# A change to a kernel

A Trainium2 kernel in raw Bass. Each change is traced through the code before it is run; then its result is given, and at the end why.

## The kernel

This version passes the check below. Parts that the changes do not touch are left out, as marked.

~~~python
from contextlib import ExitStack
import concourse.bass as bass
from concourse import mybir
ALU = mybir.AluOpType
ACT = mybir.ActivationFunctionType
AX = mybir.AxisListType
F32 = mybir.dt.float32
BF16 = mybir.dt.bfloat16
I32 = mybir.dt.int32
P = 128
B, T, D = 32, 256, 256
NT = T // P
KD = D // P
LATENT = 64
def linear_attention(nc, res, ident, x_in, wthT, wphT, wgT, prefetch):
    L2 = 2 * LATENT
    with ExitStack() as ctx:
        def sb(name, shape, dt=F32):
            return ctx.enter_context(nc.sbuf_tensor("A_" + name, shape, dt))
        def psum(name, shape):
            return ctx.enter_context(nc.psum_tensor("A_" + name, shape, F32))
        def sem(name):
            return ctx.enter_context(nc.semaphore("A_" + name))
# ... lines 24 to 26 left out
        xT = sb("xT", [P, KD, T])
# ... lines 28 to 37 left out
        weights, x_loaded, xn_ready, xT_done, xT_ready, tp_done, tp_ready = map(
            sem, "weights x_loaded xn_ready xT_done xT_ready tp_done tp_ready".split())
        tT_done, tT_ready, u_done, u_ready, v_done, v_ready, out_done, out_added = map(
# ... lines 41 to 54 left out
        def _(pool):
            def copy_x(b, i):
                if i is not None:
                    pool.wait_ge(u_done, b - 1)
                nc.gpsimd.tensor_copy(xn[:, b % 2 if i is None else i], res[:, b]).then_inc(xn_ready, 1)
# ... lines 60 to 129 left out
        def _(act):
            def copy_x(b):
                act.wait_ge(xT_done, b + 1)
                nc.scalar.activation(xT[:], ps_xT[:], ACT.Copy).then_inc(xT_ready, 1)
            def copy_theta(b):
                act.wait_ge(tT_done, b + 1)
                act.wait_ge(out_done, b)
                nc.scalar.activation(thetaT[:], ps_tT[0:LATENT], ACT.Copy).then_inc(tT_ready, 1)
            def copy_u(b):
                act.wait_ge(u_done, b + 1)
                nc.scalar.activation(u[:], ps_u[:], ACT.Copy).then_inc(u_ready, 1)
            def copy_v(b):
                act.wait_ge(v_done, b + 1)
                nc.scalar.activation(v[:], ps_v[:], ACT.Copy, scale=D ** -0.5).then_inc(v_ready, 1)
# ... lines 144 to 153 left out
        def _(dve):
# ... lines 155 to 157 left out
            def add_out(b):
                dve.wait_ge(out_done, b + 1)
                nc.vector.tensor_tensor(res[:, b], res[:, b], ps_out[:], ALU.add).then_inc(out_added, 1)
            copy_tp(0, 0)
            copy_tp(1, 1)
            add_out(0)
            copy_tp(2, 0)
            with dve.Fori(1, B // 2 - 1) as j:
                for i in range(2):
                    add_out(j * 2 + (i - 1))
                    copy_tp(j * 2 + (i + 1), 1 - i)
            add_out(B - 3)
            copy_tp(B - 1, 1)
# ... lines 171 to 181 stand in the diff
    sp.dma_start(w["bo"][:], i["L0_xattn_bo"].rearrange("(a n) -> a n", a=1).partition_broadcast(P)).then_inc(w_loaded, 16)
def cross_attention(nc, res, ident, half, eps, ctxT, ctx_loaded, w, w_loaded):
# ... lines 184 to 226 stand in the diff
        @block.gpsimd
        def _(pool):
            def norm_scale(b):
                pool.wait_ge(aggr, b + 1)
                nc.gpsimd.tensor_tensor(veps[:], mv[:, :, 1], eps[:], ALU.add).then_inc(var_eps, 1)
                pool.wait_ge(var_eps, b + 1)
                nc.gpsimd.tensor_tensor(rstd[:], veps[:], half[:], ALU.pow).then_inc(rstd_ready, 1)
            def keep_residual(b):
                pool.wait_ge(xn_ready, b + 1)
# ... lines 236 to 444 stand in the diff
                for t in range(NT):
                    last = nc.vector.bn_stats(st[:, t], res[:, b, t])
                last.then_inc(stats, 1)
                dve.wait_ge(stats, b + 1)
                dve.sem_inc(stats_seen)
                for t in range(NT):
                    last = nc.vector.bn_aggr(mv[:, t], st[:, t])
                last.then_inc(aggr, 1)
            def norm_apply(b):
                dve.wait_ge(rstd_ready, b + 1)
                dve.wait_ge(xT_done, b)
                dve.wait_ge(resid_ready, b)
                for t in range(NT):
# ... lines 458 to 515 stand in the diff
    NB = NTOK // T
    with ExitStack() as ctx:
        def sb(name, shape, dt=F32):
            return ctx.enter_context(nc.sbuf_tensor("C_" + name, shape, dt))
        def psum(name, shape):
            return ctx.enter_context(nc.psum_tensor("C_" + name, shape, F32))
# ... lines 522 to 538 left out
        xT = sb("xT", [P, KD, NTOK])
# ... lines 540 to 545 left out
        def sem(name):
            return ctx.enter_context(nc.semaphore("C_" + name))
        in_loaded, gu_loaded0, gu_loaded1, dn_loaded0, dn_loaded1, step, stats, aggr, var_eps, rstd_ready, xn_ready = map(
            sem, "in_loaded gu_loaded0 gu_loaded1 dn_loaded0 dn_loaded1 step stats aggr var_eps rstd_ready xn_ready".split())
        xT_done, xT_ready, coef_ready, cT_done, cT_ready, bias_done, acc_init = map(
            sem, "xT_done xT_ready coef_ready cT_done cT_ready bias_done acc_init".split())
        h_done, h_read, sig_ready, inter_step, inter_ready, d_done, d_read = map(
            sem, "h_done h_read sig_ready inter_step inter_ready d_done d_read".split())
# ... lines 554 to 727 left out
def retention_weights(nc, ctx):
    shapes = {"wqk": [P, KD, 2 * D], "wvg": [P, KD, 2 * D], "wgt": [P, KD, RET_H], "wo": [P, KD, D], "upto": [P, P],
# ... lines 730 to 737 left out
def gated_retention(nc, res, ident, half, eps, w, w_loaded, prefetch):
    H, HD, U = RET_H, RET_D, RET_U
    HT = H // 2
    with ExitStack() as ctx:
        def sb(name, shape, dt=F32):
            return ctx.enter_context(nc.sbuf_tensor("D_" + name, shape, dt))
        def psum(name, shape):
            return ctx.enter_context(nc.psum_tensor("D_" + name, shape, F32))
        wqk, wvg, wgt, wo, upto, after, head_mask, block_mask, sel, nsel = (w[k] for k in (
# ... lines 747 to 763 left out
        xT = sb("xT", [P, KD, T])
# ... lines 765 to 783 left out
        kT = sb("kT", [P, NT, 2, P])
# ... lines 785 to 790 left out
        oT = sb("oT", [P, 2, T])
# ... lines 792 to 801 left out
        ps_s = psum("ps_s", [P, 2, 512])
# ... lines 803 to 808 left out
        set_ready, stats, seen, aggr, var_eps, rstd_ready, xn_ready, resid_ready = map(
            sem, "set_ready stats seen aggr var_eps rstd_ready xn_ready resid_ready".split())
        xT_done, qk_done, vg_done, z_done, bc_done, bcT_done, qkT_done, qdT_done = map(
            sem, "xT_done qk_done vg_done z_done bc_done bcT_done qkT_done qdT_done".split())
        e_done, s_done, st_done, av_done, o_done, yT_done, w_done = map(
            sem, "e_done s_done st_done av_done o_done yT_done w_done".split())
        xT_ready, qk_raw, vg_raw, ssq_ready, ze_ready, zl_ready, dec_ready, qkT_ready, qdT_ready = map(
            sem, "xT_ready qk_raw vg_raw ssq_ready ze_ready zl_ready dec_ready qkT_ready qdT_ready".split())
        exp_ready, oT_ready, osq_ready, o_ready, eg_ready, yT_ready, norm_step = map(
            sem, "exp_ready oT_ready osq_ready o_ready eg_ready yT_ready norm_step".split())
        z_step, z_ready, ld_ready, f_step, f_ready, qk_ready, v_ready, att_raw, state_ready, oss_ready = map(
            sem, "z_step z_ready ld_ready f_step f_ready qk_ready v_ready att_raw state_ready oss_ready".split())
        y_step, y_ready, sg_step, sg_ready, res_ready = map(sem, "y_step y_ready sg_step sg_ready res_ready".split())
# ... lines 822 to 855 left out
            def keep_residual(b):
                pool.wait_ge(xn_ready, b + 1)
                nc.gpsimd.tensor_copy(res[:, b], xn[:]).then_inc(resid_ready, 1)
# ... lines 859 to 1101 left out
            def exponential(b, n):
                act.wait_ge(e_done, b * U + n + 1)
                nc.scalar.activation(dexp[:, n % 2], ps_e[:].rearrange("p a n -> p (a n)"), ACT.Exp).then_inc(exp_ready, 1)
            def copy_x(b):
                act.wait_ge(xT_done, b + 1)
                nc.scalar.activation(xT[:].rearrange("p k t -> p (k t)"), ps_f[0][:], ACT.Copy).then_inc(xT_ready, 1)
# ... lines 1108 to 1138 left out
            def copy_oT(b):
                act.wait_ge(av_done, b * U + U)
                nc.scalar.activation(oT[:], ps_oT[:], ACT.Copy).then_inc(oT_ready, 1)
# ... lines 1142 to 1288 left out
            def add_out(b):
                dve.wait_ge(resid_ready, b + 1)
                dve.wait_ge(w_done, b + 1)
                nc.vector.tensor_tensor(res[:, b], res[:, b], ps_f[0][:].rearrange("p (t d) -> p t d", t=NT), ALU.add)\
                    .then_inc(res_ready, 1)
# ... lines 1294 to 1341 left out
    shapes = {"bq": [P, KD], "bk": [P, KD], "wqT": [P, KD, D], "wk": [P, D], "wv": [P, D], "bv": [S, D]}
# ... lines 1343 to 1351 left out
    S = w["bv"].shape[0]
    sp.dma_start(w["bv"][:], i["L1_xattn_bv"].rearrange("(a n) -> a n", a=1).partition_broadcast(S)).then_inc(w_loaded, 16)
def cross_attention_and_tokens(nc, res, ident, ctxT, w, w_loaded, logits, gammaT, betaT, gateT, x5_d, out):
    S = ctxT.shape[2]
# ... lines 1356 to 1359 left out
        def sb(name, shape, dt=F32):
            return ctx.enter_context(nc.sbuf_tensor("E_" + name, shape, dt))
        def psum(name, shape):
            return ctx.enter_context(nc.psum_tensor("E_" + name, shape, F32))
        def sem(name):
            return ctx.enter_context(nc.semaphore("E_" + name))
        wqT, wk, wv, bq, bk, bv = (w[k] for k in ("wqT", "wk", "wv", "bq", "bk", "bv"))
# ... lines 1367 to 1380 left out
        xT = sb("xT", [P, KD, T])
        ctx_cur = sb("ctx_cur", [P, S])
        kT = sb("kT", [P, KD, S])
# ... lines 1384 to 1386 left out
        prob = sb("prob", [P, NT, S])
        rsum = sb("rsum", [P, NT])
        rinv = sb("rinv", [P, NT])
        pT = sb("pT", [S, NT, P])
# ... lines 1391 to 1397 left out
        ps_s = psum("ps_s", [P, 512])
        ps_p = psum("ps_p", [P, 512])
# ... lines 1400 to 1403 left out
        set_ready, bias_ready, stats, seen, aggr, var_eps, rstd_ready, xn_ready, resid_ready, ctx_ready = map(
            sem, "set_ready bias_ready stats seen aggr var_eps rstd_ready xn_ready resid_ready ctx_ready".split())
        xT_done, k_done, kq_done, v_done, s_done, pT_done, o_done, nT_done, l_done = map(
            sem, "xT_done k_done kq_done v_done s_done pT_done o_done nT_done l_done".split())
        xT_ready, k_ready, kq_ready, v_ready, max_ready, exp_ready, pT_ready, inv_ready, res_ready = map(
            sem, "xT_ready k_ready kq_ready v_ready max_ready exp_ready pT_ready inv_ready res_ready".split())
# ... lines 1410 to 1433 left out
            def stage_context(b):
                pool.wait_ge(v_done, b)
                nc.gpsimd.tensor_copy(ctx_cur[:], ctxT[:, b]).then_inc(ctx_ready, 1)
            def norm_scale(n, lo, hi):
                pool.wait_ge(aggr, n + 1)
                nc.gpsimd.tensor_tensor(veps[:, lo:hi], mv[:, lo:hi, :, 1], eps[:, lo:hi], ALU.add).then_inc(var_eps, 1)
                pool.wait_ge(var_eps, n + 1)
                nc.gpsimd.tensor_tensor(rstd[:, lo:hi], veps[:, lo:hi], half[:, lo:hi], ALU.pow).then_inc(rstd_ready, 1)
# ... lines 1442 to 1453 left out
            def keep_residual(b):
                pool.wait_ge(xn_ready, b + 1)
                nc.gpsimd.tensor_copy(res[:, b], xn[:]).then_inc(resid_ready, 1)
# ... lines 1457 to 1484 left out
            def project_k(b):
                pe.wait_ge(ctx_ready, b + 1)
                for m in range(KD):
                    last = nc.tensor.matmul(k_out[:, m], wk[:, m * P:(m + 1) * P], ctx_cur[:], start=True, stop=True)
                last.then_inc(k_done, 1)
# ... lines 1490 to 1495 left out
            def project_v(b):
                pe.wait_ge(v_ready, b)
                nc.tensor.matmul(ps_v[0:S, 0:D], ctx_cur[:], wv[:], start=True, stop=True).then_inc(v_done, 1)
# ... lines 1499 to 1507 left out
            def transpose_probs(b):
                pe.wait_ge(exp_ready, b * NT + NT)
                for t in range(NT):
                    last = nc.tensor.transpose(ps_p[0:S, t * P:(t + 1) * P], prob[:, t], ident[:])
                last.then_inc(pT_done, 1)
# ... lines 1513 to 1560 left out
            def copy_x(b):
                act.wait_ge(xT_done, b + 1)
                nc.scalar.activation(xT[:], ps_x[:], ACT.Copy).then_inc(xT_ready, 1)
            def copy_k(b):
                act.wait_ge(k_done, b + 1)
                for m in range(KD):
                    last = nc.scalar.activation(kT[:, m], k_out[:, m], ACT.Identity, bias=bk[:, m:m + 1])
                last.then_inc(k_ready, 1)
# ... lines 1569 to 1571 left out
            def exponential(b):
                act.wait_ge(max_ready, b + 1)
                for t in range(NT):
                    nc.scalar.activation(prob[:, t], s_out[:, t], ACT.Exp, bias=nmx[:, t:t + 1],
                                         accum_out=rsum[:, t:t + 1]).then_inc(exp_ready, 1)
            def copy_pT(b):
                act.wait_ge(pT_done, b + 1)
                nc.scalar.activation(pT[:].rearrange("s t i -> s (t i)"), ps_p[0:S, 0:NT * P], ACT.Copy).then_inc(pT_ready, 1)
# ... lines 1580 to 1628 left out
            def copy_v(b):
                dve.wait_ge(v_done, b + 1)
                nc.vector.tensor_tensor(v[:], ps_v[0:S, 0:D], bv[:], ALU.add).then_inc(v_ready, 1)
# ... lines 1632 to 1689 left out
def route(nc, ones, logits, before, table, capacity, xg, prefetch):
# ... lines 1691 to 1694 left out
    with ExitStack() as ctx:
        def sb(name, shape, dt=F32):
            return ctx.enter_context(nc.sbuf_tensor("G_" + name, shape, dt))
# ... lines 1698 to 1705 left out
        first = sb("first", [P, NTILE])
# ... lines 1707 to 1710 left out
        prob = sb("prob", [P, NTILE])
# ... lines 1712 to 1723 left out
        head = sb("head", [P, 2, NTILE], BF16)
# ... lines 1725 to 1752 left out
        def _(pe):
# ... lines 1754 to 1756 left out
            def place(i, u, first=False, last=False):
                pe.wait_ge(match_ready, i + 1)
                for c in range(TI):
                    mm = nc.tensor.matmul(ps_place[:, c, 0:PARTS * E], match[:, u, c * P:(c + 1) * P], content[:, i],
# ... lines 1761 to 1837 left out
def moe_ffn(nc, ident, half, gammaT, betaT, table, x5_d, xg, wi, wo, w_in, wi_d, wo_d, out, capacity):
    E, _, I = wi_d.shape
# ... lines 1840 to 1842 left out
    rows = out.rearrange("b t d -> (b t) d")
    with ExitStack() as ctx:
        def sb(name, shape, dt=F32):
            return ctx.enter_context(nc.sbuf_tensor("H_" + name, shape, dt))
        def psum(name, shape):
            return ctx.enter_context(nc.psum_tensor("H_" + name, shape, F32))
        def sem(name):
# ... lines 1850 to 1865 left out
        stats, seen, aggr, var_eps, rstd_ready, ng_ready, xT_done, tok_ready, h_done, h_ready, d_done, sum_ready, fin_ready = map(
# ... lines 1867 to 1876 left out
        def _(pool):
            def norm_scale(n, eps):
# ... lines 1879 to 1987 left out
        def _(dve):
# ... lines 1989 to 2005 left out
            def after(e, u, n, first):
                for t in range(TI):
                    dve.wait_ge(d_done, e * TI + 2 * (t // 2) + 2)
                    nc.vector.scalar_tensor_tensor(xg[:, u, t], ps_d[t // 2][:, t % 2], slots[:, u, t, 1:2].bitcast(F32), xg[:, u, t],
                                                   ALU.mult, ALU.add).then_inc(sum_ready, 1)
                dve.wait_ge(sum_ready, e * TI + TI)
# ... lines 2012 to 2033 left out
def program(nc, i, out):
    with ExitStack() as ctx:
        res = ctx.enter_context(nc.sbuf_tensor("res", [P, B, NT, D], F32))
        ident = ctx.enter_context(nc.sbuf_tensor("ident", [P, P], F32))
        ones = ctx.enter_context(nc.sbuf_tensor("ones", [P, P], F32))
        half = ctx.enter_context(nc.sbuf_tensor("half", [P, NT], F32))
        eps = ctx.enter_context(nc.sbuf_tensor("eps", [P, NT], F32))
        ctxT = ctx.enter_context(nc.sbuf_tensor("ctxT", [P, B, i["ctxT"].shape[2]], F32))
        set_ready = ctx.enter_context(nc.semaphore("set_ready"))
        ctx_loaded = ctx.enter_context(nc.semaphore("ctx_loaded"))
        with nc.Block() as block:
            @block.gpsimd
            def _(pool):
                nc.gpsimd.memset(half[:], -0.5)
                nc.gpsimd.memset(eps[:], 1e-5)
                nc.gpsimd.memset(ones[:], 1.0).then_inc(set_ready, 1)
                pool.wait_ge(set_ready, 1)
# ... lines 2051 to 2057 stand in the diff
            linear_attention(nc, res, ident, i["x"], i["L0_attn_W_thetaT"], i["L0_attn_W_phiT"], i["L0_attn_W_gT"], prefetch_cross)
            cross_attention(nc, res, ident, half, eps, ctxT, ctx_loaded, w, w_loaded)
        NTOK, E = B * T, i["L1_ffn_wi"].shape[0]
        before = ctx.enter_context(nc.sbuf_tensor("before", [P, P], F32))
        gateT = ctx.enter_context(nc.sbuf_tensor("gateT", [P, KD, E], F32))
        gammaT = ctx.enter_context(nc.sbuf_tensor("gammaT", [P, KD], F32))
        betaT = ctx.enter_context(nc.sbuf_tensor("betaT", [P, KD], F32))
        table = ctx.enter_context(nc.sbuf_tensor("table", [P, E * CAPACITY // P, 2], I32))
        logits = ctx.enter_context(nc.sbuf_tensor("logits", [P, NTOK // P, E], F32))
        with ExitStack() as single:
# ... lines 2068 to 2077 left out
            with ExitStack() as retention:
                w, w_loaded = retention_weights(nc, retention)
# ... lines 2080 to 2087 left out
        I = wi_d.shape[2]
        xg = ctx.enter_context(nc.sbuf_tensor("xg", [P, 2, CAPACITY // P, D], F32))
        wi = ctx.enter_context(nc.sbuf_tensor("wi", [P, 2, KD, I], F32))
        wo = ctx.enter_context(nc.sbuf_tensor("wo", [P, 2, I // P, D], F32))
        w_in = [ctx.enter_context(nc.semaphore(f"w_in{u}")) for u in range(2)]
        def prefetch_experts(sp):
            for e in range(2):
                load_experts(sp, wi, wo, w_in, wi_d, wo_d, e, e)
        route(nc, ones, logits, before, table, CAPACITY, xg, prefetch_experts)
        moe_ffn(nc, ident, half, gammaT, betaT, table, x5_d, xg, wi, wo, w_in, wi_d, wo_d, out, CAPACITY)
CAPACITY = 512
def kernel(**inputs):
    import ml_dtypes
    import numpy as np
    import concourse.bacc as bacc
# ... lines 2103 to 2110 stand in the diff
        arrays[k] = given[k]
    w, bias = given["L0_ffn_gate_up_proj"], given["L0_ffn_gate_up_proj_bias"]
    arrays["L0_ffn_gate_up"] = np.concatenate([w[..., ::2], w[..., 1::2]], -1)
    arrays["L0_ffn_gate_up_bias"] = np.concatenate([bias[:, ::2], bias[:, 1::2]], -1).reshape(len(bias), -1, P).transpose(2, 0, 1)
    for k in ("L1_xattn_bq", "L1_xattn_Wk", "L1_xattn_bk", "L1_xattn_Wv", "L1_xattn_bv", "L1_ffn_ln_gamma", "L1_ffn_ln_beta",
              "L1_ffn_wi", "L1_ffn_wo"):
        arrays[k] = given[k]
    arrays["L1_xattn_WqT"], arrays["L1_ffn_gateT"] = given["L1_xattn_Wq"].T, given["L1_ffn_gate_weight"].T
    arrays["L1_attn_wqk"] = np.concatenate([given["L1_attn_Wq"], given["L1_attn_Wk"]], 1)
# ... lines 2120 to 2122 left out
    row, col = np.arange(P)[:, None], np.arange(P)[None, :]
# ... lines 2124 to 2132 left out
    arrays = {k: np.ascontiguousarray(a) for k, a in arrays.items()}
# ... lines 2134 to 2138 left out
~~~

## The check

Each version is built for the chip and then run in the instruction-level simulator with its race detector on. The run must end, and the outputs must be finite and agree with the reference within bounds. A version can fail by a data race, a semaphore race, a deadlock, NaN or inf, wrong values, a read of memory that it has not written, or a refusal by the build. The simulator fills memory that was never written with NaN and refuses most reads of bytes that still belong to an earlier tile. The race detector takes semaphore waits and drains, with what follows from them, as order. Queue order serves between TensorE's matmuls and transposes, except in the row-tile case below; on another engine it does not order a compute instruction's write after an earlier compute instruction's read, whatever the distance. It also counts as data races, when nothing orders them, two engines on one PSUM bank and 32-partition quadrant, reads included; two matmuls from different row tiles of one tiling mode into one bank and quadrant; and two Pool instructions in which different Q7 cores both read or both write the same 16 partitions, the cores being counted from each operand's start partition. A wait on an engine's compute instruction covers its earlier compute instructions. Most reads of SBUF or PSUM bytes last written under another tensor's name are refused, padding included.

## Change 1, to the kernel above

~~~diff
--- before.py
+++ after.py
@@ -171,11 +171,11 @@
             add_out(B - 2)
             add_out(B - 1)
 def cross_attention_weights(nc, ctx, inner):
-    shapes = {"wq": [P, KD, inner], "wk": [P, inner], "wv": [P, inner], "wo": [P, inner // P, D], "bo": [P, D]}
+    shapes = {"wqT": [P, inner // P, D], "wk": [P, inner], "wv": [P, inner], "wo": [P, inner // P, D], "bo": [P, D]}
     w = {k: ctx.enter_context(nc.sbuf_tensor("B_" + k, shape, F32)) for k, shape in shapes.items()}
     return w, ctx.enter_context(nc.semaphore("B_w_loaded"))
 def load_cross_attention_weights(sp, w, w_loaded, i):
-    sp.dma_start(w["wq"][:], i["L0_xattn_Wq"].rearrange("(k p) n -> p k n", p=P)).then_inc(w_loaded, 16)
+    sp.dma_start(w["wqT"][:], i["L0_xattn_WqT"].rearrange("(m p) n -> p m n", p=P)).then_inc(w_loaded, 16)
     sp.dma_start(w["wk"][:], i["L0_xattn_Wk"]).then_inc(w_loaded, 16)
     sp.dma_start(w["wv"][:], i["L0_xattn_Wv"]).then_inc(w_loaded, 16)
     sp.dma_start(w["wo"][:], i["L0_xattn_Wo"].rearrange("(k p) n -> p k n", p=P)).then_inc(w_loaded, 16)
@@ -184,43 +184,47 @@
     H, HD, S = 16, 64, ctxT.shape[2]
     INNER = H * HD
     MT = INNER // P
-    HU = 8
-    HB = 4
-    UNITS = [(g, t) for g in range(H // HU) for t in range(NT)]
-    U = len(UNITS)
+    Q = 4
+    HQ = H // Q
+    KB = 3
+    G = 32
+    U = T // (2 * G)
+    GROUPS = [range(0, 3), range(3, 6), range(6, 8)]
+    STEPS = [(k, g) for k in range(KD) for g in range(3)]
+    NA = len(STEPS)
     with ExitStack() as ctx:
         def sb(name, shape, dt=F32):
             return ctx.enter_context(nc.sbuf_tensor("B_" + name, shape, dt))
         def psum(name, shape):
             return ctx.enter_context(nc.psum_tensor("B_" + name, shape, F32))
-        wq, wk, wv, wo, bo = (w[k] for k in ("wq", "wk", "wv", "wo", "bo"))
+        wqT, wk, wv, wo, bo = (w[k] for k in ("wqT", "wk", "wv", "wo", "bo"))
         st = sb("st", [P, NT, 6])
         mv = sb("mv", [P, NT, 2])
         veps = sb("veps", [P, NT])
         rstd = sb("rstd", [P, NT])
         xn = sb("xn", [P, NT, D])
-        xT = sb("xT", [P, KD, T])
-        ctx_cur = sb("ctx_cur", [P, S])
-        qT = sb("qT", [P, MT, T])
-        kT = sb("kT", [P, MT, S])
-        v = sb("v", [S, INNER])
-        mx = sb("mx", [P, 2, HU])
-        prob = sb("prob", [P, 2, HU * S])
-        rsum = sb("rsum", [P, U, HU])
-        rinv = sb("rinv", [P, U, HU])
-        pT = sb("pT", [S, 2, HU, P])
+        xT = sb("xT", [P, 2, KD, T])
+        ctx_k = sb("ctx_k", [P, 2, S])
+        ctx_v = sb("ctx_v", [P, KB * G])
+        kT = sb("kT", [P, MT, 2, S])
+        xk = sb("xk", [P, 2, KD, H, S])
+        v = sb("v", [P, 2, KB, HQ, HD])
+        mx = sb("mx", [P, 2, 2 * HQ])
+        prob = sb("prob", [P, 2, 2, HQ, KB * G])
+        rsum = sb("rsum", [P, U, 2 * HQ])
+        rinv = sb("rinv", [P, U, 2 * HQ])
+        pT = sb("pT", [P, KB, HQ, T])
         oT = sb("oT", [P, MT, T])
         ps_s = [psum(f"ps_s{i}", [P, 2, 512]) for i in range(2)]
-        ps_p = [psum(f"ps_p{i}", [P, 512]) for i in range(2)]
-        ps_m = [psum(f"ps_m{i}", [P, 512]) for i in range(2)]
+        ps_m = psum("ps_m", [P, 4, 512])
         def sem(name):
             return ctx.enter_context(nc.semaphore("B_" + name))
-        stats, stats_seen, aggr, var_eps, rstd_ready, xn_ready, resid_ready, ctx_ready = map(
-            sem, "stats stats_seen aggr var_eps rstd_ready xn_ready resid_ready ctx_ready".split())
-        s_done, pT_done, av_done, q_done, k_done, v_done, xT_done, w_done = map(
-            sem, "s_done pT_done av_done q_done k_done v_done xT_done w_done".split())
-        exp_ready, pT_ready, oT_ready, q_ready, k_ready, v_ready, xT_ready = map(
-            sem, "exp_ready pT_ready oT_ready q_ready k_ready v_ready xT_ready".split())
+        stats, stats_seen, aggr, var_eps, rstd_ready, xn_ready, resid_ready, ctxk_ready, ctxv_ready, pads_ready, seen = map(
+            sem, "stats stats_seen aggr var_eps rstd_ready xn_ready resid_ready ctxk_ready ctxv_ready pads_ready seen".split())
+        s_done, av_done, xk_done, k_done, v_done, xT_done, w_done = map(
+            sem, "s_done av_done xk_done k_done v_done xT_done w_done".split())
+        exp_ready, pT_ready, oT_ready, xk_ready, k_ready, v_ready, xT_ready = map(
+            sem, "exp_ready pT_ready oT_ready xk_ready k_ready v_ready xT_ready".split())
         max_ready, sub_ready, sum_ready, inv_ready, prob_ready, res_ready = map(
             sem, "max_ready sub_ready sum_ready inv_ready prob_ready res_ready".split())
         block = ctx.enter_context(nc.Block())
@@ -236,209 +240,261 @@
                 for t in range(NT):
                     last = nc.gpsimd.tensor_tensor(res[:, b, t], xn[:, t], bo[:], ALU.add)
                 last.then_inc(resid_ready, 1)
-            def stage_context(b):
-                pool.wait_ge(v_done, b * 2)
-                nc.gpsimd.tensor_copy(ctx_cur[:], ctxT[:, b]).then_inc(ctx_ready, 1)
+            def stage_keys(j, b, first=False):
+                if not first:
+                    pool.wait_ge(k_done, j * 3)
+                    pool.sem_inc(seen)
+                nc.gpsimd.tensor_copy(ctx_k[:], ctxT[:, b:b + 2] if first else ctxT[:, bass.ds(b, 2)]).then_inc(ctxk_ready, 1)
+            def stage_values(b, first=False):
+                if not first:
+                    pool.wait_ge(v_done, b * 2)
+                    pool.sem_inc(seen)
+                nc.gpsimd.tensor_copy(ctx_v[:, 0:S], ctxT[:, b]).then_inc(ctxv_ready, 1)
+            def batch(b, first=False):
+                stage_values(b, first)
+                norm_scale(b)
+                keep_residual(b)
+            nc.gpsimd.memset(ctx_v[:], 0.0).then_inc(pads_ready, 1)
+            nc.gpsimd.memset(prob[:], 0.0).then_inc(pads_ready, 1)
             pool.wait_ge(w_loaded, 80)
             pool.wait_ge(ctx_loaded, 16)
-            with pool.Fori(0, B) as b:
-                stage_context(b)
-                norm_scale(b)
-                keep_residual(b)
+            pool.wait_ge(pads_ready, 2)
+            stage_keys(0, 0, first=True)
+            batch(0, first=True)
+            with pool.Fori(0, B // 2 - 1) as j:
+                stage_keys(j + 1, j * 2 + 2)
+                batch(j * 2 + 1)
+                batch(j * 2 + 2)
+            batch(B - 1)
         @block.tensor
         def _(pe):
-            def scores(b, n):
-                g, t = UNITS[n]
-                for h in range(HU):
-                    r = h % 2 * HD
-                    m = g * HU // 2 + h // 2
-                    last = nc.tensor.matmul(ps_s[n % 2][:, h % 2, h // 2 * S:(h // 2 + 1) * S],
-                                            qT[r:r + HD, m, t * P:(t + 1) * P], kT[r:r + HD, m],
-                                            start=True, stop=True)
-                last.then_inc(s_done, 1)
-            def transpose_probs(b, n):
-                pe.wait_ge(prob_ready, b * U + n + 1)
-                for h in range(HU):
-                    if h % HB == 0 and n % 2:
-                        pe.wait_ge(pT_ready, b * 2 * U + 2 * n + h // HB - 1)
-                    last = nc.tensor.transpose(ps_p[h // HB][0:S, h % HB * P:(h % HB + 1) * P],
-                                               prob[:, n % 2, h * S:(h + 1) * S], ident[:])
-                    if h % HB == HB - 1:
-                        last.then_inc(pT_done, 1)
-            def values(b, n, bank):
-                pe.wait_ge(pT_ready, b * 2 * U + 2 * n + 2)
-                for h in range(HU):
-                    head = UNITS[n][0] * HU + h
-                    r = h % 2 * HD
-                    last = nc.tensor.matmul(ps_m[bank][r:r + HD, h // 2 * P:(h // 2 + 1) * P], v[:, head * HD:(head + 1) * HD],
-                                            pT[:, n % 2, h % 2 * HB + h // 2], start=True, stop=True)
-                last.then_inc(av_done, 1)
             def transpose_x(b, bank):
                 pe.wait_ge(xn_ready, b + 1)
                 for k in range(KD):
                     for t in range(NT):
-                        last = nc.tensor.transpose(ps_m[bank][:, k * T + t * P:k * T + (t + 1) * P],
+                        last = nc.tensor.transpose(ps_m[:, bank, k * T + t * P:k * T + (t + 1) * P],
                                                    xn[:, t, k * P:(k + 1) * P], ident[:])
                 last.then_inc(xT_done, 1)
-            def project_q(b, c, bank):
-                for m in range(2):
+            def project_k(g, bank):
+                for i, m in enumerate(GROUPS[g]):
+                    last = nc.tensor.matmul(ps_m[:, bank, i * 2 * S:(i + 1) * 2 * S], wk[:, m * P:(m + 1) * P],
+                                            ctx_k[:].rearrange("p b s -> p (b s)"), start=True, stop=True)
+                last.then_inc(k_done, 1)
+            def fold_keys(n, banks):
+                k, g = STEPS[n]
+                for i, m in enumerate(GROUPS[g]):
+                    for c in range(2):
+                        rows = slice(c * HD, (c + 1) * HD)
+                        last = nc.tensor.matmul(ps_m[:, banks[c], i * 2 * S:(i + 1) * 2 * S], wqT[rows, m, k * P:(k + 1) * P],
+                                                kT[rows, m].rearrange("p b s -> p (b s)"), start=True, stop=True)
+                last.then_inc(xk_done, 1)
+            def project_v(kb, bank, col, last):
+                for q in range(Q):
+                    mm = nc.tensor.matmul(ps_m[q * G:(q + 1) * G, bank, col:col + HQ * HD], ctx_v[:, kb * G:(kb + 1) * G],
+                                          wv[:].rearrange("p (r q n) -> p q r n", r=2, q=Q)[:, q], start=True, stop=True)
+                if last:
+                    mm.then_inc(v_done, 1)
+            def project_values(b, bank0, bank1, free0, free1):
+                pe.wait_ge(ctxv_ready, b + 1)
+                free0()
+                project_v(0, bank0, 0, False)
+                project_v(1, bank0, HQ * HD, True)
+                free1()
+                project_v(2, bank1, 0, True)
+            def scores(u, par):
+                for g in range(2):
                     for k in range(KD):
-                        last = nc.tensor.matmul(ps_m[bank][:, m * T:(m + 1) * T], wq[:, k, (2 * c + m) * P:(2 * c + m + 1) * P],
-                                                xT[:, k], start=k == 0, stop=k == KD - 1)
-                last.then_inc(q_done, 1)
-            def project_k(b, c, bank):
-                for m in range(HB):
-                    last = nc.tensor.matmul(ps_m[bank][:, m * S:(m + 1) * S], wk[:, (HB * c + m) * P:(HB * c + m + 1) * P],
-                                            ctx_cur[:], start=True, stop=True)
-                last.then_inc(k_done, 1)
-            def project_v(b, c, bank):
-                nc.tensor.matmul(ps_m[bank][0:S], ctx_cur[:], wv[:, c * 512:(c + 1) * 512],
-                                 start=True, stop=True).then_inc(v_done, 1)
+                        for q in range(Q):
+                            last = nc.tensor.matmul(
+                                ps_s[u % 2][q * G:(q + 1) * G, g, 0:HQ * S], xT[:, par, k, (2 * u + g) * G:(2 * u + g + 1) * G],
+                                xk[:, par, k].rearrange("p (r q c) s -> p q r (c s)", r=2, q=Q)[:, q],
+                                start=k == 0, stop=k == KD - 1)
+                last.then_inc(s_done, 1)
+            def values(b, par):
+                pe.wait_ge(pT_ready, b * U + U)
+                pe.wait_ge(v_ready, b * 2 + 2)
+                for r in range(2):
+                    for kb in range(KB):
+                        for q in range(Q):
+                            rows = slice(q * G, (q + 1) * G)
+                            for c in range(2):
+                                last = nc.tensor.matmul(ps_m[c * HD:(c + 1) * HD, q, r * T:(r + 1) * T], v[rows, par, kb, 2 * r + c],
+                                                        pT[rows, kb, 2 * r + c], start=kb == 0, stop=kb == KB - 1)
+                last.then_inc(av_done, 1)
             def project_out(b, t, bank):
+                pe.wait_ge(oT_ready, b * 2 + 2)
                 for m in range(MT):
-                    last = nc.tensor.matmul(ps_m[bank][:, 0:D], oT[:, m, t * P:(t + 1) * P], wo[:, m],
+                    last = nc.tensor.matmul(ps_m[:, bank, 0:D], oT[:, m, t * P:(t + 1) * P], wo[:, m],
                                             start=m == 0, stop=m == MT - 1)
                 last.then_inc(w_done, 1)
-            def body(b, more):
+            def nothing():
+                pass
+            def even(b, j, prev, more):
                 nb = b + 1
-                transpose_probs(b, 0)
                 pe.wait_ge(sub_ready, b * U + 1)
-                scores(b, 2)
-                transpose_probs(b, 1)
+                scores(2, 0)
+                if prev:
+                    project_out(b - 1, 0, 0)
                 pe.wait_ge(sub_ready, b * U + 2)
-                scores(b, 3)
-                pe.wait_ge(res_ready, b * 2)
+                scores(3, 0)
+                if prev:
+                    project_out(b - 1, 1, 1)
+                transpose_x(nb, 2)
                 if more:
-                    pe.wait_ge(ctx_ready, nb + 1)
-                    project_k(nb, 0, 0)
-                    project_k(nb, 1, 1)
-                    pe.wait_ge(k_ready, b * 2 + 3)
-                values(b, 0, 0)
+                    pe.wait_ge(ctxk_ready, j + 2)
+                    project_k(0, 3)
+                project_values(nb, 0, 1, (lambda: pe.wait_ge(res_ready, b * 2 - 1)) if prev else nothing,
+                               (lambda: pe.wait_ge(res_ready, b * 2)) if prev else nothing)
+                pe.wait_ge(xT_ready, nb + 1)
                 if more:
-                    pe.wait_ge(k_ready, b * 2 + 4)
-                    transpose_x(nb, 1)
-                pe.wait_ge(oT_ready, b * U + 1)
-                values(b, 1, 0)
-                transpose_probs(b, 2)
+                    project_k(1, 2)
+                    pe.wait_ge(k_ready, j * 3 + 4)
+                    project_k(2, 3)
+                pe.wait_ge(sub_ready, b * U + 3)
+                scores(0, 1)
+                pe.wait_ge(sub_ready, b * U + 4)
+                scores(1, 1)
+                pe.wait_ge(v_ready, nb * 2 + 2)
                 if more:
-                    pe.wait_ge(xT_ready, b + 2)
-                    project_q(nb, 0, 1)
-                transpose_probs(b, 3)
-                pe.wait_ge(oT_ready, b * U + 2)
+                    pe.wait_ge(k_ready, j * 3 + 6)
+                values(b, 0)
+            def odd(b, j, more):
+                nb = b + 1
+                pe.wait_ge(sub_ready, b * U + 1)
+                scores(2, 1)
+                project_out(b - 1, 0, 0)
+                pe.wait_ge(sub_ready, b * U + 2)
+                scores(3, 1)
                 if more:
-                    project_q(nb, 1, 0)
-                    pe.wait_ge(q_ready, b * U + 5)
-                values(b, 2, 1)
+                    fold_keys(0, (2, 3))
+                project_out(b - 1, 1, 1)
                 if more:
-                    pe.wait_ge(q_ready, b * U + 6)
-                    project_q(nb, 2, 0)
-                pe.wait_ge(oT_ready, b * U + 3)
-                values(b, 3, 1)
-                if more:
-                    pe.wait_ge(q_ready, b * U + 7)
-                    project_q(nb, 3, 0)
-                pe.wait_ge(oT_ready, b * U + 4)
-                if more:
-                    project_v(nb, 0, 1)
-                    pe.wait_ge(q_ready, b * U + 8)
-                    project_v(nb, 1, 0)
+                    pe.wait_ge(xk_ready, j * NA + 7)
+                    fold_keys(1, (2, 3))
+                    pe.wait_ge(res_ready, b * 2 - 1)
+                    transpose_x(nb, 0)
+                    pe.wait_ge(xk_ready, j * NA + 8)
+                    fold_keys(2, (2, 3))
+                    project_values(nb, 1, 0, lambda: pe.wait_ge(res_ready, b * 2), lambda: pe.wait_ge(xT_ready, nb + 1))
+                    pe.wait_ge(xk_ready, j * NA + 9)
+                    fold_keys(3, (2, 3))
+                    pe.wait_ge(v_ready, nb * 2 + 2)
+                    fold_keys(4, (0, 1))
+                    pe.wait_ge(xk_ready, j * NA + 10)
+                    fold_keys(5, (2, 3))
                     pe.wait_ge(sub_ready, b * U + 3)
-                    scores(nb, 0)
-                    pe.wait_ge(v_ready, b * 2 + 3)
-                project_out(b, 0, 1)
-                if more:
+                    pe.wait_ge(xk_ready, j * NA + 12)
+                    scores(0, 0)
                     pe.wait_ge(sub_ready, b * U + 4)
-                    scores(nb, 1)
-                    pe.wait_ge(v_ready, b * 2 + 4)
-                project_out(b, 1, 0)
+                    scores(1, 0)
+                else:
+                    pe.wait_ge(res_ready, b * 2)
+                values(b, 1)
             pe.wait_ge(w_loaded, 80)
-            pe.wait_ge(ctx_ready, 1)
-            project_k(0, 0, 0)
-            project_k(0, 1, 1)
-            pe.wait_ge(k_ready, 2)
-            transpose_x(0, 1)
+            pe.wait_ge(ctxk_ready, 1)
+            for g in range(3):
+                project_k(g, g)
+            transpose_x(0, 3)
+            pe.wait_ge(k_ready, 3)
             pe.wait_ge(xT_ready, 1)
-            project_q(0, 0, 0)
-            project_q(0, 1, 1)
-            pe.wait_ge(q_ready, 2)
-            project_q(0, 2, 0)
-            project_q(0, 3, 1)
-            pe.wait_ge(q_ready, 4)
-            project_v(0, 0, 0)
-            project_v(0, 1, 1)
+            for n in range(NA):
+                if n >= 2:
+                    pe.wait_ge(xk_ready, n - 1)
+                fold_keys(n, (n % 2 * 2, n % 2 * 2 + 1))
+            project_values(0, 0, 1, lambda: pe.wait_ge(xk_ready, NA - 1), nothing)
+            pe.wait_ge(xk_ready, NA)
             scores(0, 0)
-            scores(0, 1)
+            scores(1, 0)
             pe.wait_ge(v_ready, 2)
-            with pe.Fori(0, B - 1) as b:
-                body(b, True)
-            body(B - 1, False)
+            even(0, 0, False, True)
+            odd(1, 0, True)
+            with pe.Fori(1, B // 2 - 1) as j:
+                even(j * 2, j, True, True)
+                odd(j * 2 + 1, j, True)
+            even(B - 2, B // 2 - 1, True, False)
+            odd(B - 1, B // 2 - 1, False)
+            project_out(B - 1, 0, 0)
+            project_out(B - 1, 1, 1)
         @block.scalar
         def _(act):
-            def copy_pT(b, n):
-                for i in range(2):
-                    act.wait_ge(pT_done, b * 2 * U + 2 * n + i + 1)
-                    nc.scalar.activation(pT[:, n % 2, i * HB:(i + 1) * HB], ps_p[i][0:S], ACT.Copy).then_inc(pT_ready, 1)
-            def exponential(b, n):
-                act.wait_ge(sub_ready, b * U + n + 1)
-                nc.scalar.activation(prob[:, n % 2], prob[:, n % 2], ACT.Exp, scale=HD ** -0.5).then_inc(exp_ready, 1)
-            def copy_k(b, c, bank):
-                act.wait_ge(k_done, b * 2 + c + 1)
-                nc.scalar.activation(kT[:, c * HB:(c + 1) * HB], ps_m[bank][:, 0:HB * S], ACT.Copy).then_inc(k_ready, 1)
-            def copy_x(b, bank):
+            def exponential(b, u):
+                p = prob[:, u % 2].rearrange("p g h k -> p (g h) k")[:, :, 0:S]
+                act.wait_ge(sub_ready, b * U + u + 1)
+                nc.scalar.activation(p, p, ACT.Exp, scale=HD ** -0.5).then_inc(exp_ready, 1)
+            def copy_k(j, g, bank):
+                ms = GROUPS[g]
+                act.wait_ge(k_done, j * 3 + (g + 1))
+                nc.scalar.activation(kT[:, ms[0]:ms[-1] + 1].rearrange("p m b s -> p (m b s)"), ps_m[:, bank, 0:len(ms) * 2 * S],
+                                     ACT.Copy).then_inc(k_ready, 1)
+            def copy_folded(j, n, banks):
+                k, g = STEPS[n]
+                ms = GROUPS[g]
+                act.wait_ge(xk_done, j * NA + (n + 1))
+                for c in range(2):
+                    last = nc.scalar.activation(xk[:, :, k].rearrange("p b (m c) s -> p c m b s", c=2)[:, c, ms[0]:ms[-1] + 1],
+                                                ps_m[:, banks[c], 0:len(ms) * 2 * S].rearrange("p (m b s) -> p m b s", b=2, s=S),
+                                                ACT.Copy)
+                last.then_inc(xk_ready, 1)
+            def copy_x(b, par, bank):
                 act.wait_ge(xT_done, b + 1)
-                nc.scalar.activation(xT[:], ps_m[bank][:], ACT.Copy).then_inc(xT_ready, 1)
-            def copy_q(b, c, bank):
-                act.wait_ge(q_done, b * 4 + c + 1)
-                nc.scalar.activation(qT[:, 2 * c:2 * c + 2], ps_m[bank][:], ACT.Copy).then_inc(q_ready, 1)
-            def copy_v(b, c, bank):
-                act.wait_ge(v_done, b * 2 + c + 1)
-                nc.scalar.activation(v[:, c * 512:(c + 1) * 512], ps_m[bank][0:S], ACT.Copy).then_inc(v_ready, 1)
-            def copy_oT(b, n, bank):
-                g, t = UNITS[n]
-                act.wait_ge(av_done, b * U + n + 1)
-                nc.scalar.activation(oT[:, g * 4:(g + 1) * 4, t * P:(t + 1) * P],
-                                     ps_m[bank][:].rearrange("p (c i) -> p c i", c=4), ACT.Copy).then_inc(oT_ready, 1)
-            def body(b, more):
+                nc.scalar.activation(xT[:, par].rearrange("p k t -> p (k t)"), ps_m[:, bank], ACT.Copy).then_inc(xT_ready, 1)
+            def copy_v(b, par, bank0, bank1):
+                act.wait_ge(v_done, b * 2 + 1)
+                nc.scalar.activation(v[:, par, 0:2].rearrange("p a h d -> p (a h d)"), ps_m[:, bank0], ACT.Copy).then_inc(v_ready, 1)
+                act.wait_ge(v_done, b * 2 + 2)
+                nc.scalar.activation(v[:, par, 2].rearrange("p h d -> p (h d)"), ps_m[:, bank1, 0:HQ * HD], ACT.Copy)\
+                    .then_inc(v_ready, 1)
+            def copy_oT(b):
+                act.wait_ge(av_done, b + 1)
+                for r in range(2):
+                    nc.scalar.activation(oT[:, 4 * r:4 * r + 4], ps_m[:, :, r * T:(r + 1) * T], ACT.Copy).then_inc(oT_ready, 1)
+            def even(b, j, prev, more):
                 nb = b + 1
-                copy_pT(b, 0)
-                copy_pT(b, 1)
+                if prev:
+                    copy_oT(b - 1)
+                exponential(b, 1)
+                exponential(b, 2)
+                exponential(b, 3)
+                copy_x(nb, 1, 2)
+                if more:
+                    copy_k(j + 1, 0, 3)
+                copy_v(nb, 1, 0, 1)
+                if more:
+                    copy_k(j + 1, 1, 2)
+                    copy_k(j + 1, 2, 3)
+                exponential(nb, 0)
+            def odd(b, j, more):
+                nb = b + 1
+                copy_oT(b - 1)
+                exponential(b, 1)
                 exponential(b, 2)
                 if more:
-                    copy_k(nb, 0, 0)
-                    copy_k(nb, 1, 1)
+                    copy_folded(j + 1, 0, (2, 3))
                 exponential(b, 3)
-                copy_oT(b, 0, 0)
                 if more:
-                    copy_x(nb, 1)
-                copy_oT(b, 1, 0)
-                copy_pT(b, 2)
-                if more:
-                    copy_q(nb, 0, 1)
-                copy_pT(b, 3)
-                if more:
-                    copy_q(nb, 1, 0)
-                copy_oT(b, 2, 1)
-                if more:
-                    copy_q(nb, 2, 0)
-                copy_oT(b, 3, 1)
-                if more:
-                    copy_q(nb, 3, 0)
-                    copy_v(nb, 0, 1)
-                    copy_v(nb, 1, 0)
+                    copy_folded(j + 1, 1, (2, 3))
+                    copy_x(nb, 0, 0)
+                    copy_folded(j + 1, 2, (2, 3))
+                    copy_v(nb, 0, 1, 0)
+                    copy_folded(j + 1, 3, (2, 3))
+                    copy_folded(j + 1, 4, (0, 1))
+                    copy_folded(j + 1, 5, (2, 3))
                     exponential(nb, 0)
-                    exponential(nb, 1)
-            copy_k(0, 0, 0)
-            copy_k(0, 1, 1)
-            copy_x(0, 1)
-            for c in range(4):
-                copy_q(0, c, c % 2)
-            copy_v(0, 0, 0)
-            copy_v(0, 1, 1)
+            for g in range(3):
+                copy_k(0, g, g)
+            copy_x(0, 0, 3)
+            for n in range(NA):
+                copy_folded(0, n, (n % 2 * 2, n % 2 * 2 + 1))
+            copy_v(0, 0, 0, 1)
             exponential(0, 0)
-            exponential(0, 1)
-            with act.Fori(0, B - 1) as b:
-                body(b, True)
-            body(B - 1, False)
+            even(0, 0, False, True)
+            odd(1, 0, True)
+            with act.Fori(1, B // 2 - 1) as j:
+                even(j * 2, j, True, True)
+                odd(j * 2 + 1, j, True)
+            even(B - 2, B // 2 - 1, True, False)
+            odd(B - 1, B // 2 - 1, False)
+            copy_oT(B - 1)
         @block.vector
         def _(dve):
             def norm_stats(b):
@@ -458,58 +514,63 @@
                     last = nc.vector.tensor_scalar(xn[:, t], res[:, b, t], mv[:, t, 0:1], rstd[:, t:t + 1],
                                                    ALU.subtract, ALU.mult)
                 last.then_inc(xn_ready, 1)
-            def shift(b, n):
-                sc = ps_s[n % 2][:, :, 0:HB * S].rearrange("p a (h k) -> p a h k", k=S)
-                m = mx[:, n % 2]
-                dve.wait_ge(s_done, b * U + n + 1)
-                nc.vector.tensor_reduce(m.rearrange("p (a h) -> p a h", a=2), sc, AX.X, ALU.max).then_inc(max_ready, 1)
-                dve.wait_ge(max_ready, b * U + n + 1)
-                nc.vector.tensor_tensor(prob[:, n % 2].rearrange("p (a h k) -> p a h k", a=2, k=S), sc,
-                                        m.rearrange("p (a h) -> p a h", a=2).unsqueeze(3).to_broadcast([P, 2, HB, S]),
+            def shift(b, u):
+                sc = ps_s[u % 2][:, :, 0:HQ * S].rearrange("p g (h k) -> p g h k", k=S)
+                m = mx[:, u % 2].rearrange("p (g h) -> p g h", g=2)
+                dve.wait_ge(s_done, b * U + u + 1)
+                nc.vector.tensor_reduce(m, sc, AX.X, ALU.max).then_inc(max_ready, 1)
+                dve.wait_ge(max_ready, b * U + u + 1)
+                nc.vector.tensor_tensor(prob[:, u % 2, :, :, 0:S], sc, m.unsqueeze(3).to_broadcast([P, 2, HQ, S]),
                                         ALU.subtract).then_inc(sub_ready, 1)
-            def normalise(b, n):
-                p = prob[:, n % 2].rearrange("p (h k) -> p h k", k=S)
-                dve.wait_ge(exp_ready, b * U + n + 1)
-                nc.vector.tensor_reduce(rsum[:, n], p, AX.X, ALU.add).then_inc(sum_ready, 1)
-                dve.wait_ge(sum_ready, b * U + n + 1)
-                nc.vector.reciprocal(rinv[:, n], rsum[:, n]).then_inc(inv_ready, 1)
-                dve.wait_ge(inv_ready, b * U + n + 1)
-                nc.vector.tensor_tensor(p, p, rinv[:, n].unsqueeze(2).to_broadcast([P, HU, S]), ALU.mult).then_inc(prob_ready, 1)
-            def add_out(b, t, bank):
+            def normalise(b, u, first=False):
+                p = prob[:, u % 2].rearrange("p g h k -> p (g h) k")[:, :, 0:S]
+                dve.wait_ge(exp_ready, b * U + u + 1)
+                nc.vector.tensor_reduce(rsum[:, u], p, AX.X, ALU.add).then_inc(sum_ready, 1)
+                dve.wait_ge(sum_ready, b * U + u + 1)
+                nc.vector.reciprocal(rinv[:, u], rsum[:, u]).then_inc(inv_ready, 1)
+                dve.wait_ge(inv_ready, b * U + u + 1)
+                nc.vector.tensor_tensor(p, p, rinv[:, u].unsqueeze(2).to_broadcast([P, 2 * HQ, S]), ALU.mult).then_inc(prob_ready, 1)
+                dve.wait_ge(prob_ready, b * U + u + 1)
+                if not first:
+                    dve.wait_ge(av_done, b)
+                for g in range(2):
+                    tok = slice((2 * u + g) * G, (2 * u + g + 1) * G)
+                    last = nc.vector.transpose(pT[:, :, :, tok].rearrange("p a h j -> p h a j"),
+                                               prob[:, u % 2, g].rearrange("p h (a j) -> p h a j", j=G))
+                last.then_inc(pT_ready, 1)
+            def add_out(b, t):
                 dve.wait_ge(w_done, b * 2 + t + 1)
-                nc.vector.tensor_tensor(res[:, b, t], res[:, b, t], ps_m[bank][:, 0:D], ALU.add).then_inc(res_ready, 1)
-            def body(b, more):
+                nc.vector.tensor_tensor(res[:, b, t], res[:, b, t], ps_m[:, t, 0:D], ALU.add).then_inc(res_ready, 1)
+            def body(b, first=False, more=True):
                 nb = b + 1
-                dve.wait_ge(pT_done, b * 2 * U + 2)
+                normalise(b, 0, first)
+                normalise(b, 1, first)
                 shift(b, 2)
                 if more:
                     norm_stats(nb)
-                dve.wait_ge(pT_done, b * 2 * U + 4)
                 shift(b, 3)
                 if more:
                     norm_apply(nb)
-                normalise(b, 2)
-                normalise(b, 3)
+                normalise(b, 2, first)
+                if not first:
+                    dve.wait_ge(resid_ready, b)
+                    add_out(b - 1, 0)
+                    add_out(b - 1, 1)
+                normalise(b, 3, first)
                 if more:
-                    dve.wait_ge(pT_done, b * 2 * U + 6)
                     shift(nb, 0)
-                    normalise(nb, 0)
-                dve.wait_ge(resid_ready, b + 1)
-                add_out(b, 0, 1)
-                if more:
-                    dve.wait_ge(pT_done, b * 2 * U + 8)
                     shift(nb, 1)
-                    normalise(nb, 1)
-                add_out(b, 1, 0)
+            dve.wait_ge(pads_ready, 2)
             norm_stats(0)
             norm_apply(0)
             shift(0, 0)
             shift(0, 1)
-            normalise(0, 0)
-            normalise(0, 1)
-            with dve.Fori(0, B - 1) as b:
-                body(b, True)
-            body(B - 1, False)
+            body(0, first=True)
+            with dve.Fori(1, B - 1) as b:
+                body(b)
+            body(B - 1, more=False)
+            for t in range(NT):
+                add_out(B - 1, t)
 def expert_ffn(nc, res, ident, half, idx_d, rw_d, wgu_d, bgu_d, wdn_d, bdn_d, prefetch):
     E, NTOK = wgu_d.shape[0], idx_d.shape[0]
     TI = NTOK // P
@@ -2051,7 +2112,7 @@
                 nc.gpsimd.affine_select(out=ident[:], in_=ones[:], compare_op=ALU.is_equal, fill=0.0, base=0,
                                         pattern=[[-1, P]], channel_multiplier=1)
         with ExitStack() as cross:
-            w, w_loaded = cross_attention_weights(nc, cross, i["L0_xattn_Wq"].shape[1])
+            w, w_loaded = cross_attention_weights(nc, cross, i["L0_xattn_Wk"].shape[1])
             def prefetch_cross(sp):
                 sp.dma_start(ctxT[:], i["ctxT"].rearrange("b p s -> p b s")).then_inc(ctx_loaded, 16)
                 load_cross_attention_weights(sp, w, w_loaded, i)
@@ -2103,8 +2164,9 @@
     from concourse.bass_utils import run_bass_kernel_spmd
     nc = bacc.Bacc("TRN2", target_bir_lowering=False, num_devices=1)
     given = {k: np.asarray(v) for k, v in inputs.items()}
-    arrays = {k: given[k] for k in ("x", "L0_xattn_Wq", "L0_xattn_Wk", "L0_xattn_Wv", "L0_xattn_Wo", "L0_xattn_bo")}
+    arrays = {k: given[k] for k in ("x", "L0_xattn_Wk", "L0_xattn_Wv", "L0_xattn_Wo", "L0_xattn_bo")}
     arrays["ctxT"] = given["ctx_512"].transpose(0, 2, 1)
+    arrays["L0_xattn_WqT"] = given["L0_xattn_Wq"].T
     for k in ("L0_attn_W_theta", "L0_attn_W_phi", "L0_attn_W_g"):
         arrays[k + "T"] = given[k].T
     for k in ("L0_ffn_router_indices", "L0_ffn_routing_weights", "L0_ffn_down_proj", "L0_ffn_down_proj_bias"):
~~~

### Trace

1. Hunks in order.
 - Weights: `wq` becomes `wqT` [P, 8, 256], loaded from `L0_xattn_WqT`.
 - Set-up: new constants `Q, HQ, KB, G, GROUPS, STEPS`. New buffers are `xT` (two slots), `ctx_k`, `ctx_v`, `kT`, `xk`, `v`, padded `prob`, and `pT`. PSUM is `ps_s` 2×2 banks plus `ps_m` 4 banks. New semaphores are `ctxk_ready, ctxv_ready, pads_ready, seen, xk_done, xk_ready`; the q and pT_done ones are gone.
 - Pool: `stage_keys`, `stage_values`, `batch`, two memsets.
 - PE: `fold_keys`, quadrant `scores`, row-tiled `values`, `even`/`odd` bodies.
 - ACT: matching copies and exponentials.
 - DVE: `shift`, `normalise` with 32×32 transposes, `add_out` moved one batch later.
 - Host: `WqT` array, inner size taken from `Wk`.

2. Loading. Five DMAs of 16 still give `w_loaded` 80. `wqT` row m*128+p belongs to head 2m+c at rows c*64. `arrays["L0_xattn_WqT"]` supplies the name. PSUM is 4 + 4 = 8 banks. `xk` and `pT` are the large additions; S is not printed, but three groups of 2S columns in one bank force S ≤ 85. At S = 85 the sum is `res` 65536, `ctxT` 10880, weights 25600, `xk` 21760, `pT` 12288, `oT` 8192 and about 26 KiB of smaller buffers, near 167 KiB of 208. It fits.

3. Index mapping. Does the head order agree? `wv` viewed as (r q n) gives head 8r+2q+c on quadrant q, slot 2r+c. `scores` reads `xk` as (r q c), the same head. `values` writes bank q, columns r*T, rows c*64. `oT[:, 4 * r:4 * r + 4]` then holds m = 4r+q, and head 2m+c = 8r+2q+c. The three agree. Keys beyond S are zero in `ctx_v` and `prob` through the memsets, and every writer keeps to `0:S`, so the padding contributes zero.

4. PSUM accumulation. In `scores` k is outer and q inner, but each q owns its own quadrant, so `start` clears only that quadrant's bits, as the Trainium skill's PSUM page describes. In `values` group (q, c) owns bank q and quadrants of c; r=1 starts after r=0 has run all three kb. In `fold_keys` row tile 0 goes to `banks[0]` and row tile 64 to `banks[1]`; `values` sends row tile q only to bank q. No bank takes two row tiles of one mode.

5. Bank reuse, prologue. `project_k` uses 0, 1, 2 and `transpose_x` 3; `k_ready` 3 and `xT_ready` 1 close them. Fold n≥2 waits `xk_ready` n-1, the copy of fold n-2. `project_values(0,0,1)` waits `xk_ready` 5, fold 4 in banks 0/1. That one closes.

6. Even b=0, then b=2 (j=1). For b=0, bank 2 is free by `xk_ready` 6 and banks 0/1 by `v_ready` 2. `project_k(1, 2)` follows `xT_ready` 2; `project_k(2, 3)` follows `k_ready` 4; `values` follows `v_ready` 4 and `k_ready` 6. For b=2, `project_out` waits `oT_ready` 4, releasing all four banks; `project_values` waits `res_ready` 3 then 4, the two adds of batch 1.

7. Odd b=1. Fold 0 overwrites `xk` for both parities; can `scores(3, 1)` still be reading it? ACT's copy waits `xk_done` 7, incremented by a matmul later than those scores, and matmuls complete in order. Bank 0 is freed by `res_ready` 1, bank 1 by `res_ready` 2, bank 0 again by `xT_ready` 3, banks 2/3 by successive `xk_ready` 7 to 10. `scores(0, 0)` waits for 12, all six folds. `values(1, 1)` then finds all banks copied. At b=31 `res_ready` 62 and the earlier `oT_ready` wait do it.

8. DVE write-after-read on `prob`. `shift(b, 2)` writes `prob[:, 0]` after the transposes of `normalise(b, 0)` read it. Queue order would not serve, but `dve.wait_ge(max_ready, ...)` waits on a reduce issued after those transposes, which covers them. `mx` slots are separated by the `sum_ready` waits in between. `pT` against PE is held by `dve.wait_ge(av_done, b)`.

9. Cycles. For batch b, DVE's adds need `exp(b, 2)`, which ACT issues before any copy that depends on `res_ready`. `shift(nb, 0)` needs `scores(0)`, which PE issues before `values(b)`. Pool's `stage_keys(j+1)` waits `k_done` 3(j+1), already issued in the previous pair. For j=14 the keys are 30 and 31, then `batch(31)`. No cycle appears.

10. `add_out` and Pool's residual. `keep_residual(b)` on Pool writes `res[:, b, t]` from `xn` and `bo` and gives `resid_ready` b+1. `add_out(b)` on DVE reads and writes the same bytes. Inside `body(b)` the lines are `dve.wait_ge(resid_ready, b)` then `add_out(b - 1, 0)`. At b=1 this waits for 1, which is `keep_residual(0)`. At b=31 it waits for 31, which is `keep_residual(30)`. Both match the batch added.

11. What about the last batch? After `body(B - 1, more=False)` come `for t in range(NT): add_out(B - 1, t)`. The definition holds only `dve.wait_ge(w_done, b * 2 + t + 1)`, so 63 and 64. `keep_residual(31)` gives `resid_ready` 32. The removed body waited `resid_ready, b + 1`, which was 32 on its last trip; no line now waits for 32. `norm_apply(31)` waits only `resid_ready` 31.

12. Could another chain order them? `keep_residual(31)` is the final work of `batch(B - 1)` on Pool, with no later Pool increment. PE's last waits on Pool are for `ctxv_ready` 32, given earlier in that batch, before `norm_scale`. ACT waits on nothing from Pool. `w_done` 63 therefore says nothing of Pool's write. In time Pool very likely finishes first, so values would agree, but nothing orders the accesses.

13. Remaining places. `nc.vector.transpose` on 4-D views of fp32 is in whole 32-blocks on SBUF, which the 32×32 block description allows; the Trainium skill does not state an operand-rank limit. `pads_ready` is incremented only by Pool and waited for at its full value 2. `seen` has no waiter.

14. Weighing. The fault is the final `add_out(31, t)` against Pool's `keep_residual(31)` on `res[:, 31]`: a write on Pool and a read and write on DVE with no semaphore path. It is present on every schedule for a detector that counts only waits and drains, with what follows from them. A build objection to the transpose view is a lesser possibility. The forecast is a data race.

Verdict before the run: it fails with a data race (chance of passing: 5 in 100).

### Result

The version failed with a data race.

~~~text
RaceCondition: Single-core race (core 0)
READ(res) without proper synchronization with prior op WRITE(res) which is Pool instruction #219, but this READ is only synchronized with Pool instructions through #218.
Prior Instruction I-548 :  PL TensorTensor wait:S[B_xn_ready]>=32 out=[dt.float32@res_set+15872:[[16384, 128], [1, 256]]] in=[dt.float32@B_xn_set:[[512, 128], [1, 256]], dt.float32@B_bo_set:[[256, 128], [1, 256]]] op=AluOpType.add 
Current Instruction I-2236 : DVE TensorTensor wait:S[B_w_done]>=63 out=[dt.float32@res_set+15872:[[16384, 128], [1, 256]]] in=[dt.float32@res_set+15872:[[16384, 128], [1, 256]], dt.float32@B_ps_m_set:[[2048, 128], [1, 256]]] op=AluOpType.add  update:S[B_res_ready]++1
~~~

## Trying a fix

Steps 11 and 12 found this fault. Pool #219, I-548, is the t=0 add of `keep_residual(31)` on `res`; DVE's I-2236 is `add_out(B - 1, 0)`, which waits only for `B_w_done` 63. A wait for `resid_ready` 32 must come before both final adds.

~~~diff
--- before.py
+++ after.py
@@ -570,4 +570,5 @@
                 body(b)
             body(B - 1, more=False)
+            dve.wait_ge(resid_ready, B)
             for t in range(NT):
                 add_out(B - 1, t)
~~~

`resid_ready` reaches 32 on the last of Pool's two adds for batch 31, and that increment covers the earlier add, so both final reads and writes of `res` are ordered. Pool's `keep_residual(31)` waits only for `xn_ready` 32, given in DVE's last pass of `norm_apply`, so no cycle arises. The count is reached exactly once. The remaining risk is a second fault elsewhere in the large rewrite that the first one hid, such as an unordered access or a wrong value. Chance of passing: 82 in 100.

The patched version passed the check.

The run confirms that one wait for `resid_ready` at `B`, 32, ends the report. It tested the wait only before both final adds, and the patched version was not run on a chip. The patch cures the fault: DVE's accesses to `res[:, 31]` now follow Pool's writes. It gives up no part of the change and leaves the overlap inside the loop alone.

## Why change 1 failed

The removed body protected these lines with `dve.wait_ge(resid_ready, b + 1)` before its own batch's adds. The deferred adds inside the new body kept a matching wait, and the peeled ones after it did not.

The rule, in the overview page of the Trainium skill, is that engines run in parallel and only semaphores order them. A chip is exposed too: a late Pool write would overwrite the sum or be missed by it. Whether timing ever allows that is not run.

The trace in hindsight. Steps 10 to 12 decided it and hold on recount. Step 12's remark that Pool "very likely finishes first" is a timing guess. Step 13 left the transpose view's operand rank open. The failing version ran as far as the final add, so that view did not stop the build, and the patched version passed, which settles the step 13 doubt for the simulator only.

To carry over. When a loop's consumer is moved one trip later and its last use is peeled out after the loop, recount every wait the old body made at its final value. Here the peeled adds needed `resid_ready` 32 and the body stopped at 31.
